# Bidirectional decayed attention, gated recurrence and top-two mixture-of-experts layer

A Trainium2 kernel in raw Bass, and a series of changes to it. Each change is traced through the code, then its result is given.

The kernel walks over four batches of 256 tokens. The vector engine runs the decay scans and gating, the scalar engine the exponentials and tanh functions, and the tensor engine the gate projections, the transposes and the router logits. While batch n is in its attention part, the ten shared-expert chunks of batch m = n - 1 are interleaved on the same three engines: the tensor engine fills a PSUM bank `c % 4`, the scalar engine writes `TG[:, c % 2, :]`, and the vector engine writes `TGG` and `ACTS`. Counting semaphores order the engines and the DMAs, with thresholds such as `m * (NSH * IC) + (c + 1)` computed from the batch and the chunk. After the batches, rows are scattered into expert slots, and 23 tiles of routed experts are computed and added into `out` by accumulating DMAs.

## The inputs

The reference program's inputs, by name, type and shape:

~~~text
x: float32 [4, 256, 256]
fside_BxSxS_0: float32 [4, 256, 256]
cond_512: float32 [4, 64]
L0_cond_w: float32 [256]
L0_cond_u: float32 [256]
L0_attn_W_in: float32 [256, 256]
L0_attn_b_in: float32 [256]
L0_attn_W_gate: float32 [256, 256]
L0_attn_b_gate: float32 [256]
L0_attn_forget_lambda: float32 [256]
L0_cond2_w: float32 [256]
L0_cond2_u: float32 [256]
L0_ffn_w_router: float32 [8, 256]
L0_ffn_wg: float32 [8, 640, 256]
L0_ffn_wu: float32 [8, 640, 256]
L0_ffn_wd: float32 [8, 256, 640]
L0_ffn_sg: float32 [2, 640, 256]
L0_ffn_su: float32 [2, 640, 256]
L0_ffn_sd: float32 [2, 256, 640]
~~~

## The kernel

This version passes the check below. Parts that the changes do not touch are left out, as marked.

~~~python
from contextlib import ExitStack
import numpy as np
import concourse.bass as bass
from concourse import mybir
ALU = mybir.AluOpType
ACT = mybir.ActivationFunctionType
F32 = mybir.dt.float32
I32 = mybir.dt.int32
U32 = mybir.dt.uint32
AX_X = mybir.AxisListType.X
P = 128
B, T, C = 4, 256, 256
TD = 64
E, NSH, I = 8, 2, 640
CC = C // P
NTOK = B * T
TT = NTOK // P
TB = T // P
IC = I // P
GU = 2 * I
WCOLS = CC * GU + IC * C
DOWN = CC * GU
NTILES = 2 * TT + E - 1
NPAD = NTILES + 1
SEG = T + 1
W1 = CC * SEG + 1
BEFORE_PROJECT = 6
BEFORE_BETA = 8
NPAR = 7 * CC
RES = 4
ROW = C + 4
LIM = 30.0
EXP_LIM = float(np.exp(np.float32(LIM)))
def build(nc, ctx, xT, fT_d, cond, params, winT, wgateT, wrT, wall, slots, out):
    def sem(name):
        return ctx.enter_context(nc.semaphore(name))
    s_const_in = sem("const_in")
    s_f0_in = sem("f0_in")
    s_frest_in = sem("frest_in")
    s_x0_in = sem("x0_in")
    s_xrest_in = sem("xrest_in")
    s_attnw_in = sem("attnw_in")
    s_shared_in = sem("shared_in")
    s_early_in = sem("early_in")
    s_late_in = sem("late_in")
    s_slots_init = sem("slots_init")
    s_out_stored = sem("out_stored")
    s_consts = sem("consts")
    s_ident_ok = sem("ident_ok")
# ... lines 50 to 159 left out
    def sb(name, shape, dt=F32):
        return ctx.enter_context(nc.sbuf_tensor("sb_" + name, shape, dt))
    WE = sb("weights", [P, E + NSH, WCOLS])
# ... lines 163 to 165 left out
    XR = sb("x2_rows", [P, TT, ROW])
    IDENT2 = sb("ident_twice", [P, P])
    BASE = sb("base_rows", [P, TB, C])
    ACTS = sb("shared_act", [P, NSH, IC, T])
    TG = sb("tanh_gate", [P, 2, T])
    TGG = sb("gate_times_tanh", [P, 2, T])
    WIN = sb("w_in", [P, 2, CC, C])
    WR = sb("w_router", [P, CC, E])
    IDENT = sb("ident", [P, P])
    TRI = sb("tri", [P, P])
    ONES = sb("ones", [P, T])
    ZROW = sb("zero_row", [P, ROW])
    COND = sb("cond", [P, B, TD])
    PAR = sb("params", [P, 96])
    XS = sb("slot_rows", [P, 2, ROW])
    XST = sb("slot_x_t", [P, 2, CC, P])
    WT = sb("slot_weight", [P, NPAD])
    WM = sb("slot_weight_tmp", [P, NPAD])
    TK = sb("slot_token", [P, NPAD])
    TI = sb("slot_token_idx", [P, 2], U32)
    LG = sb("neg_logits", [P, TT, E])
    SC = sb("scores", [P, TT, E])
    MX = sb("top8", [P, TT, E])
    IX = sb("top8_idx", [P, TT, E], U32)
    IXF = sb("top2_idx", [P, 2, TT])
    OH = sb("onehot", [P, 2, TT, E])
    SEL = sb("chosen", [P, TT, E])
    TOT = sb("tile_totals", [P, E, TT])
    INC = sb("running_totals", [P, E, TT])
    POS = sb("positions", [P, E, TT])
    CMP = sb("compare", [P, NPAD, E])
    NT = sb("tiles_of_expert", [P, E])
    CT = sb("tiles_up_to", [P, E])
    ST = sb("first_slot", [P, E])
    SLF = sb("slot_f", [P, 2 * TT])
    SLI = sb("slot_idx", [P, 2 * TT], U32)
    EJF = sb("tile_expert", [P, NPAD])
    EJI = sb("tile_expert_i", [P, NPAD], I32)
    WS = sb("weight_sum", [P, TT])
    IOE = sb("iota_e", [P, TT, E])
    IO128 = sb("iota_128", [P, E, E])
    IOJ = sb("iota_tiles", [P, NPAD, E])
    MASK = sb("scan_mask", [P, E, TT])
# ... lines 209 to 215 left out
    assert at <= 96
    def par(name, i=0, n=None):
        a, k = col[name]
        return PAR[:, a + i:a + i + (k if n is None else n)]
    late = WE[:, RES:E, :].rearrange("p e n -> p (e n)")
    used = [0]
    def carve(region, at, n):
        a = at[0]
        at[0] += n
        return region[:, a:a + n]
    EK = carve(late, used, 2 * W1).rearrange("p (k w) -> p k w", k=2)
    EU = [carve(late, used, 2 * CC * T).rearrange("p (k n) -> p k n", k=2) for _ in range(2)]
    D = [carve(late, used, W1) for _ in range(2)]
    SF = carve(late, used, 2 * W1).rearrange("p (k w) -> p k w", k=2)
    SBK = carve(late, used, 2 * W1).rearrange("p (k w) -> p k w", k=2)
    TH = carve(late, used, CC * T)
    THR = carve(late, used, CC * T)
    THI = carve(late, used, CC * T)
    AL = carve(late, used, W1)
    XB = carve(late, used, W1)
    H = carve(late, used, W1)
    BT = THR
    XA = carve(late, used, CC * NTOK).rearrange("p (c n) -> p c n", c=CC)
    FA = carve(late, used, CC * NTOK).rearrange("p (c n) -> p c n", c=CC)
# ... lines 240 to 242 left out
    SG = carve(dead, used2, I)
    GA = carve(dead, used2, I)
    GAT = carve(dead, used2, I)
    YB = carve(dead, used2, 2 * C).rearrange("p (b n) -> p b n", b=2)
    def data(w1):
        return w1[:, 1:W1].rearrange("p (c t) -> p c t", c=CC)[:, :, 0:T]
    def two(a):
        return a.rearrange("p (c t) -> p c t", c=CC)
    PS = ctx.enter_context(nc.psum_tensor("ps", [P, 8, 512], F32))
# ... lines 252 to 256 left out
    LOGC = TB * E
    CUMC, TOTC = 64, 64 + TT * E
    block = ctx.enter_context(nc.Block())
    @block.sync
    def _(sp):
        rows = "(c p) n -> p c n"
        fv, xv = fT_d.rearrange(rows, p=P), xT.rearrange(rows, p=P)
        sp.dma_start(FA[:, :, 0:T], fv[:, :, 0:T]).then_inc(s_f0_in, 16)
        sp.dma_start(XA[:, :, 0:T], xv[:, :, 0:T]).then_inc(s_x0_in, 16)
        sp.dma_start(WIN[:, 0, :, :], winT.rearrange(rows, p=P)).then_inc(s_attnw_in, 16)
        sp.dma_start(WIN[:, 1, :, :], wgateT.rearrange(rows, p=P)).then_inc(s_attnw_in, 16)
        sp.dma_start(WR[:, :, :], wrT.rearrange(rows, p=P)).then_inc(s_attnw_in, 16)
        sp.dma_start(FA[:, :, T:], fv[:, :, T:]).then_inc(s_frest_in, 16)
        sp.dma_start(XA[:, :, T:], xv[:, :, T:]).then_inc(s_xrest_in, 16)
        for j in range(NSH):
            sp.dma_start(WE[:, E + j, :], wall[E + j]).then_inc(s_shared_in, 16)
        sp.wait_ge(s_zrow, 2)
        slot_v = slots.rearrange("(j p) c -> p j c", p=P)
        sp.dma_start(slot_v, ZROW[:, :].unsqueeze(1).to_broadcast([P, NPAD, ROW])).then_inc(s_slots_init, 16)
        sp.dma_start(out[NTOK:NTOK + P, :], ZROW[:, 0:C]).then_inc(s_out_stored, 16)
        for e in range(RES):
            sp.dma_start(WE[:, e, :], wall[e]).then_inc(s_early_in, 16)
        out_v = out[0:NTOK, :].rearrange("(b t p) c -> p b t c", b=B, p=P)
        with sp.Fori(1, B) as n:
            sp.wait_ge(s_base, n)
            sp.dma_start(out_v[:, bass.ds(n - 1, 1), :, :], BASE[:, :, :].unsqueeze(1)).then_inc(s_out_stored, 16)
        sp.wait_ge(s_z1, B)
        for e in range(RES, E):
            sp.dma_start(WE[:, e, :], wall[e]).then_inc(s_late_in, 16)
        sp.wait_ge(s_base, B)
        sp.dma_start(out_v[:, B - 1, :, :], BASE[:, :, :]).then_inc(s_out_stored, 16)
        sp.wait_ge(s_rows_done, 16 * 2 * TT)
        tiles = slots.rearrange("(j p) c -> p j c", p=P)
# ... lines 290 to 299 left out
    def _(pool):
# ... lines 301 to 325 left out
        for k in range(2):
            for tt in range(TT):
                j = k * TT + tt
                g.indirect_dma_start(slots, bass.IndirectOffsetOnAxis(SLI[:, j:j + 1], axis=0),
                                     XR[:, tt, :], None).then_inc(s_rows_done, 16)
        def accumulate(t, p, first=False):
            pool.wait_ge(s_y_done, t + 1)
            if not first:
                pool.wait_ge(s_acc, 16 * t)
            pool.sem_inc(s_turn, 1)
            pool.wait_ge(s_out_stored, 16 * (B + 1))
            g.indirect_dma_start(out, bass.IndirectOffsetOnAxis(TI[:, p:p + 1], axis=0), YB[:, p, :],
                                 None, compute_op=ALU.add).then_inc(s_acc, 16)
        accumulate(0, 0, first=True)
        with pool.Fori(0, NTILES // 2) as h:
            for k in range(2):
                accumulate(2 * h + (1 + k), (1 + k) % 2)
        pool.wait_ge(s_acc, 16 * NTILES)
    def tokens(tile, n):
        return tile[:, :, n * T:(n + 1) * T] if isinstance(n, int) else tile[:, :, bass.ds(n * T, T)]
    def first(n):
        return isinstance(n, int) and n == 0
    def column(name, n, i=0):
        a, _ = col[name]
        return PAR[:, a + i + n:a + i + n + 1] if isinstance(n, int) else PAR[:, bass.ds(n + (a + i), 1)]
    @block.scalar
    def _(act):
        a = nc.scalar
        act.dma_start(PAR[:, 0:NPAR], params).then_inc(s_const_in, 16)
        act.dma_start(COND[:, :, :], cond.partition_broadcast(P)).then_inc(s_const_in, 16)
        def keys(n, n1):
            act.wait_ge(s_kmin, n1)
            a.activation(data(EK[:, 0, :]), data(EK[:, 1, :]), ACT.Exp).then_inc(s_ek, 1)
        def decays(n, n1, L):
            for cc in range(CC):
                last = a.activation(D[L][:, 1 + cc * SEG:1 + cc * SEG + T], ONES[:, :], ACT.Copy,
                                    scale=column("dec", n, (L * CC + cc) * B))
            last.then_inc((s_d0, s_d1)[L], 1)
        def exp_uk(n, n1, L):
            for cc in range(CC):
                last = a.activation(EU[L][:, 0, cc * T:(cc + 1) * T], tokens(FA, n)[:, cc, :], ACT.Exp,
                                    bias=par("u", L * CC + cc, 1))
            last.then_inc((s_eu0, s_eu1)[L], 1)
        def next_keys(n, n1):
            n2 = n + 2 if isinstance(n, int) else act.snap(n + 2)
            keys(n1, n2)
            decays(n1, n2, 0)
            exp_uk(n1, n2, 0)
        def tanh_x(n, n1):
            if first(n):
                act.wait_ge(s_x0_in, 16)
            else:
                act.wait_ge(s_xrest_in, 16)
            a.activation(two(TH), tokens(XA, n), ACT.Tanh, scale=0.5).then_inc(s_th0, 1)
        def invert(n, n1, L):
            act.wait_ge((s_den0, s_den1)[L], n1)
            if L == 1:
                act.wait_ge(s_xb0, n1)
            a.activation(Z1[:, :, :], two(EU[L][:, 0, :]), ACT.Ln).then_inc((s_ln0, s_ln1)[L], 1)
            act.wait_ge((s_ln0, s_ln1)[L], n1)
            a.activation(Z1[:, :, :], Z1[:, :, :], ACT.Exp, scale=-1.0).then_inc((s_rc0, s_rc1)[L], 1)
        def gates(n, n1):
            act.wait_ge(s_gate_r, n1)
            for cc in range(CC):
                last = a.activation(THR[:, cc * T:(cc + 1) * T], psR[:, cc * T:(cc + 1) * T], ACT.Tanh,
                                    scale=0.5, bias=par("hb", 2 + cc, 1))
            last.then_inc(s_thr, 1)
            act.wait_ge(s_thr, n1)
            for cc in range(CC):
                last = a.activation(AL[:, 1 + cc * SEG:1 + cc * SEG + T], THR[:, cc * T:(cc + 1) * T], ACT.Exp,
                                    scale=par("sc", cc, 1), bias=par("sc", cc, 1))
            last.then_inc(s_al, 1)
            act.wait_ge(s_gate_i, n1)
            for cc in range(CC):
                last = a.activation(THI[:, cc * T:(cc + 1) * T], psI[:, cc * T:(cc + 1) * T], ACT.Tanh,
                                    scale=0.5, bias=par("hb", cc, 1))
            last.then_inc(s_thi, 1)
            act.wait_ge(s_al, n1)
            a.activation(two(BT), data(AL), ACT.Square).then_inc(s_sq, 1)
            act.wait_ge(s_sq, n1)
            a.activation(BT, BT, ACT.Identity, scale=-1.0, bias=par("one")).then_inc(s_om, 1)
        def beta(n, n1):
            act.wait_ge(s_om, n1)
            a.activation(BT, BT, ACT.Sqrt, bias=par("eps")).then_inc(s_beta, 1)
        def tanh_x1(n, n1):
            act.wait_ge(s_x1, n1)
            a.activation(two(TH), X1T[:, :, :], ACT.Tanh, scale=0.5).then_inc(s_th1, 1)
        def rows(n, n1):
            act.wait_ge(s_x2t, n1)
            dst = XR[:, 2 * n:2 * n + 2, 0:C] if isinstance(n, int) else XR[:, bass.ds(2 * n, 2), 0:C]
            a.copy(dst, psR.rearrange("p (t c) -> p t c", t=TB)).then_inc(s_xr, 1)
        def base_rows(m, m1):
            act.wait_ge(s_down_done, m1)
            act.wait_ge(s_out_stored, 16 * m1)
            a.activation(BASE[:, :, :].rearrange("p t c -> p (t c)"), psB, ACT.Copy,
                         scale=0.5).then_inc(s_base, 1)
        def tanh_gate(m, c):
            act.wait_ge(s_gu_done, m * (NSH * IC) + (c + 1))
            if c >= 2:
                act.wait_ge(s_act_done, m * (NSH * IC) + (c - 1))
            a.activation(TG[:, c % 2, :], PS[:, c % 4, 0:T], ACT.Tanh, scale=0.5).then_inc(s_tg_done, 1)
        act.wait_ge(s_const_in, 32)
        a.activation(par("ew"), par("w"), ACT.Exp).then_inc(s_par0, 1)
        act.wait_ge(s_par0, 1)
        a.activation(par("dec0"), par("ew"), ACT.Exp, scale=-1.0).then_inc(s_par1, 1)
        keys(0, 1)
        act.wait_ge(s_cond_s, 1)
        a.activation(par("ctt"), par("ct"), ACT.Tanh, scale=0.5).then_inc(s_cond_t, 1)
# ... lines 434 to 436 left out
        act.wait_ge(s_ones_ok, 1)
        decays(0, 1, 0)
        exp_uk(0, 1, 0)
        decays(0, 1, 1)
        exp_uk(0, 1, 1)
        tanh_x(0, 1)
        invert(0, 1, 0)
        act.wait_ge(s_sc_ok, 1)
        gates(0, 1)
        beta(0, 1)
        invert(0, 1, 1)
        tanh_x1(0, 1)
        next_keys(0, 1)
        def batch(n, n1, m, last):
            rows(m, n)
            decays(n, n1, 1)
            exp_uk(n, n1, 1)
            tanh_x(n, n1)
            tanh_gate(m, 0)
            invert(n, n1, 0)
            for c in range(1, BEFORE_PROJECT):
                tanh_gate(m, c)
            gates(n, n1)
            for c in range(BEFORE_PROJECT, BEFORE_BETA):
                tanh_gate(m, c)
            beta(n, n1)
            invert(n, n1, 1)
            tanh_x1(n, n1)
            for c in range(BEFORE_BETA, NSH * IC):
                tanh_gate(m, c)
            if not last:
                next_keys(n, n1)
            base_rows(m, n)
        with act.Fori(1, B - 1) as n:
            n1 = act.snap(n + 1)
            batch(n, n1, act.snap(n - 1), False)
        batch(B - 1, B, B - 2, True)
        rows(B - 1, B)
        tanh_gate(B - 1, 0)
        tanh_gate(B - 1, 1)
        act.wait_ge(s_lg, B)
        a.activation(SC[:, :, :], LG[:, :, :], ACT.Exp).then_inc(s_r_e, 1)
        for c in range(2, NSH * IC):
            tanh_gate(B - 1, c)
        base_rows(B - 1, B)
        def slot_x(t, p, first):
            act.wait_ge(s_xt_done, t + 1)
            if not first:
                act.wait_ge(s_at_done, t - 1)
                act.wait_ge(s_up_done, t - 1)
            a.copy(XST[:, p, :, :].rearrange("p c n -> p (c n)"), psX).then_inc(s_xst_done, 1)
        def silu(t, p, first):
            act.wait_ge(s_gate_done, t + 1)
            if not first:
                act.wait_ge(s_ga_done, t)
            a.activation(SG, psGU[p][:, 0:I], ACT.Silu).then_inc(s_sg_done, 1)
        def act_t(t):
            act.wait_ge(s_at_done, t + 1)
            a.copy(GAT, psA).then_inc(s_att_done, 1)
        slot_x(0, 0, True)
        slot_x(1, 1, True)
        silu(0, 0, True)
        with act.Fori(0, NTILES // 2) as h:
            for k in range(2):
                t = act.snap(2 * h + (1 + k))
                p = (1 + k) % 2
                act_t(t - 1)
                slot_x(t + 1, 1 - p, False)
                silu(t, p, False)
        act_t(NTILES - 1)
    @block.vector
    def _(dve):
        v = nc.vector
        for row in (EK[:, 0, :], EK[:, 1, :], D[0], D[1], AL, XB):
            v.memset(row[:, 0:W1:SEG], 0.0)
        v.memset(par("eps"), 1e-6)
        v.memset(par("one"), 1.0)
        v.memset(ONES[:, :], 1.0).then_inc(s_ones_ok, 1)
        def key_min(n, n1):
            dve.wait_ge(s_f0_in if first(n) else s_frest_in, 16)
            v.tensor_scalar(data(EK[:, 1, :]), tokens(FA, n), LIM, None, ALU.min).then_inc(s_kmin, 1)
        key_min(0, 1)
        dve.wait_ge(s_const_in, 32)
        v.scalar_tensor_tensor(par("la"), par("lam"), -1.0, par("lam"), ALU.mult, ALU.max).then_inc(s_thr_lam, 1)
        v.tensor_reduce(par("ct"), COND[:, :, :], AX_X, ALU.add).then_inc(s_cond_s, 1)
        v.tensor_scalar(par("hb"), par("bias"), 0.5, None, ALU.mult)
        dve.wait_ge(s_cond_t, 1)
        v.tensor_scalar(par("df"), par("ctt"), 0.25, 0.75, ALU.mult, ALU.add).then_inc(s_df, 1)
        v.tensor_scalar(par("os"), par("ctt"), -0.05, -0.45, ALU.mult, ALU.add)
        dve.wait_ge(s_df, 1)
        dve.wait_ge(s_par1, 1)
        for lc in range(2 * CC):
            last = v.tensor_scalar(par("dec", lc * B, B), par("df"), par("dec0", lc, 1), None, ALU.mult)
        last.then_inc(s_decay_f, 1)
        def softplus():
            dve.wait_ge(s_par2, 1)
            v.tensor_scalar(par("lq"), par("lt"), 2.0, None, ALU.add).then_inc(s_par3, 1)
            dve.wait_ge(s_par3, 1)
            v.reciprocal(par("ls"), par("lq")).then_inc(s_par3, 1)
            dve.wait_ge(s_par3, 2)
            v.tensor_tensor(par("ls"), par("ls"), par("lt"), ALU.mult).then_inc(s_par3, 1)
            dve.wait_ge(s_par3, 3)
            v.tensor_tensor(par("ls2"), par("ls"), par("ls"), ALU.mult).then_inc(s_par3, 1)
            dve.wait_ge(s_par3, 4)
            v.tensor_scalar(par("lp"), par("ls2"), 1.0 / 17, None, ALU.mult).then_inc(s_par3, 1)
            step = 5
            for k in (15, 13, 11, 9, 7, 5, 3):
                dve.wait_ge(s_par3, step)
                v.scalar_tensor_tensor(par("lp"), par("lp"), 1.0 / k, par("ls2"), ALU.add,
                                       ALU.mult).then_inc(s_par3, 1)
                step += 1
            dve.wait_ge(s_par3, step)
            v.scalar_tensor_tensor(par("lp"), par("lp"), 1.0, par("ls"), ALU.add, ALU.mult).then_inc(s_par3, 1)
            v.tensor_scalar(par("lm"), par("lam"), 0.0, None, ALU.max).then_inc(s_par3, 1)
            dve.wait_ge(s_par3, step + 2)
            v.scalar_tensor_tensor(par("lq"), par("lp"), 2.0, par("lm"), ALU.mult, ALU.add).then_inc(s_par3, 1)
            dve.wait_ge(s_par3, step + 3)
            v.tensor_scalar(par("sc"), par("lq"), -4.0, None, ALU.mult).then_inc(s_sc_ok, 1)
        def keys(n, n1):
            dve.wait_ge(s_ek, n1)
            v.tensor_tensor(data(EK[:, 1, :]), data(EK[:, 0, :]), tokens(FA, n), ALU.mult).then_inc(s_ekv, 1)
        def euk_v(n, n1, L):
            dve.wait_ge((s_eu0, s_eu1)[L], n1)
            v.scalar_tensor_tensor(two(EU[L][:, 1, :]), two(EU[L][:, 0, :]), EXP_LIM, tokens(FA, n), ALU.min,
                                   ALU.mult).then_inc((s_euv0, s_euv1)[L], 1)
        def scans(n, n1, L, back):
            if not back:
                dve.wait_ge((s_d0, s_d1)[L], n1)
                dve.wait_ge(s_ekv, n1)
            for k in range(2):
                if back:
                    last = v.tensor_tensor_scan(SBK[:, k, ::-1], D[L][:, ::-1], EK[:, k, ::-1], 0.0,
                                                ALU.mult, ALU.add)
                else:
                    last = v.tensor_tensor_scan(SF[:, k, :], D[L], EK[:, k, :], 0.0, ALU.mult, ALU.add)
            if back:
                last.then_inc((s_sc0, s_sc1)[L], 1)
        def sums(n, n1, L):
            dve.wait_ge((s_sc0, s_sc1)[L], n1)
            for cc in range(CC):
                a0 = 1 + cc * SEG
                last = v.scalar_tensor_tensor(SF[:, :, a0:a0 + T], SBK[:, :, a0 + 1:a0 + 1 + T], D[L][:, a0:a0 + 1],
                                              SF[:, :, a0:a0 + T], ALU.mult, ALU.add)
            last.then_inc((s_fb0, s_fb1)[L], 1)
            dve.wait_ge((s_fb0, s_fb1)[L], n1)
            dve.wait_ge((s_euv0, s_euv1)[L], n1)
            v.scalar_tensor_tensor(two(EU[L][:, 0, :]), two(EU[L][:, 0, :]), EXP_LIM, data(SF[:, 0, :]), ALU.min,
                                   ALU.add).then_inc((s_sum0, s_sum1)[L], 1)
            v.tensor_tensor(two(EU[L][:, 1, :]), data(SF[:, 1, :]), two(EU[L][:, 1, :]),
                            ALU.add).then_inc((s_sum0, s_sum1)[L], 1)
            dve.wait_ge((s_sum0, s_sum1)[L], 2 * n + 1)
            v.tensor_scalar(EU[L][:, 0, :], EU[L][:, 0, :], 1e-8, None, ALU.max).then_inc((s_den0, s_den1)[L], 1)
        def gated(n, n1, L, dst, m, between=()):
            dve.wait_ge((s_rc0, s_rc1)[L], n1)
            dve.wait_ge((s_den0, s_den1)[L], n1)
            v.tensor_tensor(two(EU[L][:, 0, :]), two(EU[L][:, 0, :]), Z1[:, :, :],
                            ALU.mult).then_inc((s_t0, s_t1)[L], 1)
            dve.wait_ge((s_sum0, s_sum1)[L], 2 * n1)
            v.scalar_tensor_tensor(two(EU[L][:, 1, :]), two(EU[L][:, 1, :]), column("os", n), Z1[:, :, :],
                                   ALU.mult, ALU.mult).then_inc((s_nr0, s_nr1)[L], 1)
            for step in between[0:1]:
                step()
            dve.wait_ge((s_t0, s_t1)[L], n1)
            dve.wait_ge((s_nr0, s_nr1)[L], n1)
            v.scalar_tensor_tensor(EU[L][:, 1, :], EU[L][:, 0, :], -2.0, EU[L][:, 1, :], ALU.add,
                                   ALU.mult).then_inc((s_zp0, s_zp1)[L], 1)
            for step in between[1:2]:
                step()
            for step in between[2:3]:
                step()
            dve.wait_ge((s_th0, s_th1)[L], n1)
            dve.wait_ge((s_zp0, s_zp1)[L], n1)
            if L == 1 and m is not None:
                dve.wait_ge(s_gu_done, n * (NSH * IC))
            v.scalar_tensor_tensor(dst[:, :, :], two(TH), 1.0, two(EU[L][:, 1, :]), ALU.add,
                                   ALU.mult).then_inc((s_z0, s_z1)[L], 1)
        def attention(n, n1):
            dve.wait_ge(s_thi, n1)
            v.scalar_tensor_tensor(data(XB), two(THI), 1.0, Z1[:, :, :], ALU.add, ALU.mult).then_inc(s_xb0, 1)
            dve.wait_ge(s_xb0, n1)
            dve.wait_ge(s_beta, n1)
            v.scalar_tensor_tensor(data(XB), data(XB), 0.5, two(BT), ALU.mult, ALU.mult).then_inc(s_xb, 1)
            dve.wait_ge(s_xb, n1)
            v.tensor_tensor_scan(H, AL, XB, 0.0, ALU.mult, ALU.add).then_inc(s_h, 1)
            dve.wait_ge(s_h, n1)
            dve.wait_ge(s_x0_in if first(n) else s_xrest_in, 16)
            v.tensor_tensor(X1T[:, :, :], tokens(XA, n), data(H), ALU.add).then_inc(s_x1, 1)
        def neg_logits(n, n1):
            dve.wait_ge(s_lgt, n1)
            dst = LG[:, 2 * n:2 * n + 2, :] if isinstance(n, int) else LG[:, bass.ds(2 * n, 2), :]
            v.tensor_scalar(dst, psL[:, 0:LOGC].rearrange("p (t e) -> p t e", t=TB), -1.0, 88.0, ALU.mult,
                            ALU.min).then_inc(s_lg, 1)
        def shared_mul(m, c):
            dve.wait_ge(s_tg_done, m * (NSH * IC) + (c + 1))
            v.scalar_tensor_tensor(TGG[:, c % 2, :], TG[:, c % 2, :], 1.0, PS[:, c % 4, 0:T], ALU.add,
                                   ALU.mult).then_inc(s_tgg_done, 1)
        def shared_out(m, c):
            j, ic = divmod(c, IC)
            dve.wait_ge(s_tgg_done, m * (NSH * IC) + (c + 1))
            v.tensor_tensor(ACTS[:, j, ic, :], TGG[:, c % 2, :], PS[:, c % 4, T:2 * T],
                            ALU.mult).then_inc(s_act_done, 1)
        def shared_act(m, c):
            shared_mul(m, c)
            shared_out(m, c)
        def front(n, n1, m):
            def other(*cs):
                if m is not None:
                    for c in cs:
                        shared_act(m, c)
            keys(n, n1)
            scans(n, n1, 0, False)
            scans(n, n1, 0, True)
            if m is not None:
                neg_logits(m, n)
            euk_v(n, n1, 0)
            sums(n, n1, 0)
            other(0)
            if m is None:
                softplus()
            euk_v(n, n1, 1)
            if m is None:
                gated(n, n1, 0, Z1, None)
            else:
                gated(n, n1, 0, Z1, m, (lambda: shared_mul(m, 1), lambda: shared_out(m, 1)))
            scans(n, n1, 1, False)
            other(2, 3)
            scans(n, n1, 1, True)
            other(4, 5)
            sums(n, n1, 1)
            other(*range(6, BEFORE_BETA - 1))
            attention(n, n1)
            other(BEFORE_BETA - 1)
            if m is None:
                gated(n, n1, 1, X2T, m)
            else:
                gated(n, n1, 1, X2T, m, (lambda: shared_mul(m, 8), lambda: shared_out(m, 8),
                                         lambda: shared_mul(m, 9)))
                shared_out(m, 9)
        front(0, 1, None)
        key_min(1, 2)
        with dve.Fori(1, B - 1) as n:
            n1 = dve.snap(n + 1)
            front(n, n1, dve.snap(n - 1))
            key_min(n1, dve.snap(n + 2))
        front(B - 1, B, B - 2)
        neg_logits(B - 1, B)
        M = B - 1
        shared_act(M, 0)
        shared_act(M, 1)
        fl = "p t e -> p (t e)"
        dve.wait_ge(s_r_e, 1)
        v.tensor_scalar(SC[:, :, :], SC[:, :, :], 1.0, None, ALU.add).then_inc(s_r_e1, 1)
        dve.wait_ge(s_r_e1, 1)
        v.reciprocal(SC[:, :, :].rearrange(fl), SC[:, :, :].rearrange(fl)).then_inc(s_r_s, 1)
# ... lines 691 to 757 left out
        dve.wait_ge(s_r_ejr, 1)
        v.tensor_scalar(EJF[:, :], EJF[:, :], float(E - 1), None, ALU.min).then_inc(s_r_ejm, 1)
        dve.wait_ge(s_r_ejm, 1)
        v.tensor_copy(EJI[:, :], EJF[:, :]).then_inc(s_ej_done, 1)
# ... lines 762 to 764 left out
        def weights(t, p, loads):
            dve.wait_ge(xs[p], loads)
            c1 = (slice(t, t + 1) if isinstance(t, int) else bass.ds(t, 1))
            v.tensor_scalar(WM[:, c1], XS[:, p, C:C + 1], EJF[:, c1], XS[:, p, C + 2:C + 3], ALU.is_equal,
                            ALU.mult).then_inc(s_w0_done, 1)
            v.tensor_copy(TK[:, c1], XS[:, p, C + 3:C + 4])
            dve.wait_ge(s_w0_done, t + 1)
            v.tensor_tensor(WT[:, c1], WM[:, c1], XS[:, p, C + 1:C + 2], ALU.add).then_inc(s_w_done, 1)
        def gate_up(t, p, first):
            dve.wait_ge(s_sg_done, t + 1)
            dve.wait_ge(s_up_done, t + 1)
            if not first:
                dve.wait_ge(s_at_done, t)
            v.tensor_tensor(GA, SG, psGU[p][:, I:2 * I], ALU.mult).then_inc(s_ga_done, 1)
        def weighted(t, p, wait_acc):
            dve.wait_ge(s_dn_done, t + 1)
            if wait_acc:
                dve.wait_ge(s_acc, 16 * (t - 1))
            c1 = (slice(t, t + 1) if isinstance(t, int) else bass.ds(t, 1))
            v.tensor_scalar(YB[:, p, :], psGU[p][:, GU:GU + C], WT[:, c1], None, ALU.mult)
            v.tensor_copy(TI[:, p:p + 1], TK[:, c1]).then_inc(s_y_done, 1)
        weights(0, 0, 16)
        gate_up(0, 0, True)
        for t in (1, 2):
            weights(t, t % 2, 16 * (t // 2 + 1))
            gate_up(t, t % 2, False)
            weighted(t - 1, (t - 1) % 2, False)
        with dve.Fori(1, NTILES // 2) as h:
            for k in range(2):
                t = dve.snap(2 * h + (1 + k))
                p = (1 + k) % 2
                weights(t, p, (h + (1 + k)) * 16)
                gate_up(t, p, False)
                weighted(t - 1, 1 - p, True)
        weighted(NTILES - 1, (NTILES - 1) % 2, True)
    @block.tensor
    def _(pe):
        mm = nc.tensor.matmul
        def project(n, n1):
            pe.wait_ge(s_z0, n1)
            if first(n):
                pe.wait_ge(s_attnw_in, 48)
            else:
                pe.wait_ge(s_xr, n)
            for g, ps, done in ((1, psR, s_gate_r), (0, psI, s_gate_i)):
                for ec in range(CC):
                    for dc in range(CC):
                        last = mm(ps[:, ec * T:(ec + 1) * T], WIN[:, g, dc, ec * P:(ec + 1) * P], Z1[:, dc, :],
                                  start=(dc == 0), stop=(dc == CC - 1))
                last.then_inc(done, 1)
        def to_rows(n, n1):
            pe.wait_ge(s_z1, n1)
            pe.wait_ge(s_thi, n1)
            for tt in range(TB):
                for cc in range(CC):
                    last = nc.tensor.transpose(psR[:, tt * C + cc * P:tt * C + (cc + 1) * P],
                                               X2T[:, cc, tt * P:(tt + 1) * P], IDENT[:, :])
            last.then_inc(s_x2t, 1)
            if not first(n):
                pe.wait_ge(s_lg, n)
            for tt in range(TB):
                for cc in range(CC):
                    last = mm(psL[:, tt * E:(tt + 1) * E], X2T[:, cc, tt * P:(tt + 1) * P], WR[:, cc, :],
                              start=(cc == 0), stop=(cc == CC - 1))
            last.then_inc(s_lgt, 1)
            if not first(n):
                pe.wait_ge(s_base, n)
            for tt in range(TB):
                for cc in range(CC):
                    mm(psB[:, tt * C + cc * P:tt * C + (cc + 1) * P], X1T[:, cc, tt * P:(tt + 1) * P],
                       IDENT2[:, :], start=(tt + cc == 0), stop=False)
        def shared_gate_up(m, chunks):
            for c in chunks:
                j, ic = divmod(c, IC)
                if c >= 4:
                    pe.wait_ge(s_act_done, m * (NSH * IC) + (c - 3))
                for g in range(2):
                    for hc in range(CC):
                        a0 = hc * GU + g * I + ic * P
                        last = mm(PS[:, c % 4, g * T:(g + 1) * T], WE[:, E + j, a0:a0 + P], X2T[:, hc, :],
                                  start=(hc == 0), stop=(hc == CC - 1))
                last.then_inc(s_gu_done, 1)
        def shared_down(m):
            for j in range(NSH):
                for tt in range(TB):
                    for ic in range(IC):
                        if tt == 0:
                            pe.wait_ge(s_act_done, m * (NSH * IC) + (j * IC + ic + 1))
                        a0 = DOWN + ic * C
                        last = mm(psB[:, tt * C:(tt + 1) * C], ACTS[:, j, ic, tt * P:(tt + 1) * P],
                                  WE[:, E + j, a0:a0 + C], start=False,
                                  stop=(j + tt + ic == NSH + TB + IC - 3))
            last.then_inc(s_down_done, 1)
        pe.wait_ge(s_ident_ok, 2)
        project(0, 1)
        to_rows(0, 1)
        pe.wait_ge(s_shared_in, 16 * NSH)
        def batch(n, n1, m):
            shared_gate_up(m, range(BEFORE_PROJECT))
            project(n, n1)
            shared_gate_up(m, range(BEFORE_PROJECT, NSH * IC))
            shared_down(m)
            to_rows(n, n1)
        with pe.Fori(1, B - 1) as n:
            batch(n, pe.snap(n + 1), pe.snap(n - 1))
        batch(B - 1, B, B - 2)
        shared_gate_up(B - 1, range(IC))
        pe.wait_ge(s_r_sel, 1)
        pe.wait_ge(s_tri0, 1)
        pe.wait_ge(s_ones_ok, 1)
        sel = SEL[:, :, :].rearrange("p t e -> p e t")
        mm(psL[:, CUMC:CUMC + TT * E], TRI[:, :], sel, start=True, stop=True)
        mm(psL[:, TOTC:TOTC + TT * E], ONES[:, 0:P], sel, start=True, stop=True).then_inc(s_r_cnt, 1)
        shared_gate_up(B - 1, range(IC, NSH * IC))
        shared_down(B - 1)
        pe.wait_ge(s_ej_done, 1)
        pe.wait_ge(s_early_in, 16 * RES)
        pe.wait_ge(s_late_in, 16 * (E - RES))
        xs = (s_xs_a, s_xs_b)
        wflat = WE[:, :, :].rearrange("p e n -> p (e n)")
        def expert(t):
            c1 = (slice(t, t + 1) if isinstance(t, int) else bass.ds(t, 1))
            return pe.value_load(EJI[0:1, c1], min_val=0, max_val=E - 1)
        def slot_x(t, p, loads, first):
            pe.wait_ge(xs[p], loads)
            if not first:
                pe.wait_ge(s_xst_done, t)
            for cc in range(CC):
                last = nc.tensor.transpose(psX[:, cc * P:(cc + 1) * P], XS[:, p, cc * P:(cc + 1) * P], IDENT[:, :])
            last.then_inc(s_xt_done, 1)
        def gate_up(t, p, wait_y):
            e = expert(t)
            pe.wait_ge(s_xst_done, t + 1)
            for b0 in range(0, GU, 512):
                if b0 == 1024 and wait_y:
                    pe.wait_ge(s_y_done, t - 1)
                n = min(512, GU - b0)
                for hc in range(CC):
# ... lines 903 to 907 left out
        def act_t(t):
            pe.wait_ge(s_ga_done, t + 1)
            for ic in range(IC):
                last = nc.tensor.transpose(psA[:, ic * P:(ic + 1) * P], GA[:, ic * P:(ic + 1) * P], IDENT[:, :])
            last.then_inc(s_at_done, 1)
        def down(t, p):
            e = expert(t)
            pe.wait_ge(s_att_done, t + 1)
            for ic in range(IC):
                last = mm(psGU[p][:, GU:GU + C], GAT[:, ic * P:(ic + 1) * P],
                          wflat[:, bass.ds(e * WCOLS + (DOWN + ic * C), C)], start=(ic == 0), stop=(ic == IC - 1))
            last.then_inc(s_dn_done, 1)
# ... lines 920 to 937 left out
def kernel(x, fside_BxSxS_0, cond_512, L0_cond_w, L0_cond_u, L0_attn_W_in, L0_attn_b_in, L0_attn_W_gate,
# ... lines 939 to 942 left out
    def arr(a):
        return np.ascontiguousarray(np.asarray(a))
    def columns(*vectors):
        return arr(np.concatenate([arr(v).reshape(CC, P).T for v in vectors], axis=1))
    def weights(g, u, d):
        g, u, d = arr(g), arr(u), arr(d)
        n = g.shape[0]
        gu = np.concatenate([g.transpose(0, 2, 1), u.transpose(0, 2, 1)], axis=2)
        gu = gu.reshape(n, CC, P, GU).transpose(0, 2, 1, 3).reshape(n, P, CC * GU)
        dn = d.transpose(0, 2, 1).reshape(n, IC, P, C).transpose(0, 2, 1, 3).reshape(n, P, IC * C)
        return np.concatenate([gu, dn], axis=2)
# ... lines 954 to 966 left out
    args = {k: nc.dram_tensor(k, a.shape, mybir.dt.from_np(a.dtype), kind="ExternalInput").ap()
            for k, a in arrays.items()}
    slots = nc.dram_tensor("slots", [NPAD * P, ROW], F32, kind="Internal").ap()
    out = nc.dram_tensor("out", [NTOK + P, C], F32, kind="ExternalOutput").ap()
# ... lines 971 to 976 left out
~~~

## The check

Each version is built for the chip and then run in the instruction-level simulator with its race detector on. The run must end, and the outputs must be finite and agree with the reference within bounds. A version can fail by a data race (a PSUM bank conflict among them), a semaphore race, a deadlock, NaN or inf, wrong values, a read of memory that it has not written, or a refusal by the build. The simulator fills memory that was never written with NaN and refuses most reads of bytes that still belong to an earlier tile.

## Change 1, to the kernel above

~~~diff
--- before.py
+++ after.py
@@ -25,7 +25,7 @@
 SEG = T + 1
 W1 = CC * SEG + 1
 BEFORE_PROJECT = 6
-BEFORE_BETA = 8
+BEFORE_BETA = 7
 NPAR = 7 * CC
 RES = 4
 ROW = C + 4
@@ -602,8 +602,6 @@
                                    ALU.mult).then_inc((s_zp0, s_zp1)[L], 1)
             for step in between[1:2]:
                 step()
-            for step in between[2:3]:
-                step()
             dve.wait_ge((s_th0, s_th1)[L], n1)
             dve.wait_ge((s_zp0, s_zp1)[L], n1)
             if L == 1 and m is not None:
@@ -619,7 +617,7 @@
             dve.wait_ge(s_xb, n1)
             v.tensor_tensor_scan(H, AL, XB, 0.0, ALU.mult, ALU.add).then_inc(s_h, 1)
             dve.wait_ge(s_h, n1)
-            dve.wait_ge(s_x0_in if first(n) else s_xrest_in, 16)
+            dve.wait_ge(s_x0_in if isinstance(n, int) else s_xrest_in, 16)
             v.tensor_tensor(X1T[:, :, :], tokens(XA, n), data(H), ALU.add).then_inc(s_x1, 1)
         def neg_logits(n, n1):
             dve.wait_ge(s_lgt, n1)
@@ -663,15 +661,10 @@
             scans(n, n1, 1, True)
             other(4, 5)
             sums(n, n1, 1)
-            other(*range(6, BEFORE_BETA - 1))
+            other(*range(6, BEFORE_BETA))
             attention(n, n1)
-            other(BEFORE_BETA - 1)
-            if m is None:
-                gated(n, n1, 1, X2T, m)
-            else:
-                gated(n, n1, 1, X2T, m, (lambda: shared_mul(m, 8), lambda: shared_out(m, 8),
-                                         lambda: shared_mul(m, 9)))
-                shared_out(m, 9)
+            gated(n, n1, 1, X2T, m)
+            other(*range(BEFORE_BETA, NSH * IC))
         front(0, 1, None)
         key_min(1, 2)
         with dve.Fori(1, B - 1) as n:
~~~

Chunks 7 to 9 of the shared experts move after the second `gated` call, `BEFORE_BETA` becomes 7, and `attention` picks its `XA` wait by whether `n` is an integer. Two things are to be checked: whether `s_act_done` gets far enough for every gate-up chunk before `gated` waits on `s_gu_done`, and whether `XA` for batch `B - 1` is ordered after its load.

Before `attention`, the vector engine finishes chunk 0, chunk 1 inside the first `gated`, then `other(2, 3)`, `other(4, 5)` and `range(6, 7)`. That puts `s_act_done` at 10m + 7. Gate-up chunk c waits for 10m + c - 3, so chunk 9 asks for 10m + 6. The scalar engine issues `tanh_gate(m, 6)` after `gates` and before `beta`, so chunk 6 does not depend on `attention`. All ten gate-ups can run, and `s_gu_done` reaches 10n for the wait in `gated`. Chunks 7 to 9 follow; `tanh_gate(m, 9)` asks for 10m + 8, which chunk 7 completes.

For the peeled batch, n is the integer 3, so `attention` names `s_x0_in`, while `tokens(XA, n)` lies in `XA[:, :, T:]`, loaded with `s_xrest_in`. The loop `dve.Fori(1, B - 1)` has already run with n in a register, and there the same line waited for `s_xrest_in` at 16. One DMA fills every column from T on, so that earlier wait in the vector engine's own stream covers batch 3.

Verdict: it passes the check.

Result: the version passed the check.

## Change 2, on top of change 1

~~~diff
--- before.py
+++ after.py
@@ -24,8 +24,8 @@
 NPAD = NTILES + 1
 SEG = T + 1
 W1 = CC * SEG + 1
-BEFORE_PROJECT = 6
-BEFORE_BETA = 7
+BEFORE_PROJECT = 5
+BEFORE_BETA = 6
 NPAR = 7 * CC
 RES = 4
 ROW = C + 4
@@ -452,9 +452,9 @@
             decays(n, n1, 1)
             exp_uk(n, n1, 1)
             tanh_x(n, n1)
-            tanh_gate(m, 0)
+            tanh_gate(m, 1)
             invert(n, n1, 0)
-            for c in range(1, BEFORE_PROJECT):
+            for c in range(2, BEFORE_PROJECT):
                 tanh_gate(m, c)
             gates(n, n1)
             for c in range(BEFORE_PROJECT, BEFORE_BETA):
@@ -464,13 +464,7 @@
             tanh_x1(n, n1)
             for c in range(BEFORE_BETA, NSH * IC):
                 tanh_gate(m, c)
-            if not last:
-                next_keys(n, n1)
             base_rows(m, n)
-        with act.Fori(1, B - 1) as n:
-            n1 = act.snap(n + 1)
-            batch(n, n1, act.snap(n - 1), False)
-        batch(B - 1, B, B - 2, True)
         rows(B - 1, B)
         tanh_gate(B - 1, 0)
         tanh_gate(B - 1, 1)
@@ -513,7 +507,7 @@
         v.memset(par("one"), 1.0)
         v.memset(ONES[:, :], 1.0).then_inc(s_ones_ok, 1)
         def key_min(n, n1):
-            dve.wait_ge(s_f0_in if first(n) else s_frest_in, 16)
+            dve.wait_ge(s_f0_in if isinstance(n, int) else s_frest_in, 16)
             v.tensor_scalar(data(EK[:, 1, :]), tokens(FA, n), LIM, None, ALU.min).then_inc(s_kmin, 1)
         key_min(0, 1)
         dve.wait_ge(s_const_in, 32)
@@ -648,16 +642,16 @@
                 neg_logits(m, n)
             euk_v(n, n1, 0)
             sums(n, n1, 0)
-            other(0)
+            other(0, 1)
             if m is None:
                 softplus()
             euk_v(n, n1, 1)
             if m is None:
                 gated(n, n1, 0, Z1, None)
             else:
-                gated(n, n1, 0, Z1, m, (lambda: shared_mul(m, 1), lambda: shared_out(m, 1)))
+                gated(n, n1, 0, Z1, m, (lambda: shared_mul(m, 2), lambda: shared_out(m, 2)))
             scans(n, n1, 1, False)
-            other(2, 3)
+            other(3)
             scans(n, n1, 1, True)
             other(4, 5)
             sums(n, n1, 1)
@@ -813,14 +807,14 @@
                     last = nc.tensor.transpose(psR[:, tt * C + cc * P:tt * C + (cc + 1) * P],
                                                X2T[:, cc, tt * P:(tt + 1) * P], IDENT[:, :])
             last.then_inc(s_x2t, 1)
-            if not first(n):
+            if not isinstance(n, int):
                 pe.wait_ge(s_lg, n)
             for tt in range(TB):
                 for cc in range(CC):
                     last = mm(psL[:, tt * E:(tt + 1) * E], X2T[:, cc, tt * P:(tt + 1) * P], WR[:, cc, :],
                               start=(cc == 0), stop=(cc == CC - 1))
             last.then_inc(s_lgt, 1)
-            if not first(n):
+            if not isinstance(n, int):
                 pe.wait_ge(s_base, n)
             for tt in range(TB):
                 for cc in range(CC):
@@ -852,15 +846,14 @@
         project(0, 1)
         to_rows(0, 1)
         pe.wait_ge(s_shared_in, 16 * NSH)
-        def batch(n, n1, m):
+        with pe.Fori(1, B) as n:
+            n1 = pe.snap(n + 1)
+            m = pe.snap(n - 1)
             shared_gate_up(m, range(BEFORE_PROJECT))
             project(n, n1)
             shared_gate_up(m, range(BEFORE_PROJECT, NSH * IC))
             shared_down(m)
             to_rows(n, n1)
-        with pe.Fori(1, B - 1) as n:
-            batch(n, pe.snap(n + 1), pe.snap(n - 1))
-        batch(B - 1, B, B - 2)
         shared_gate_up(B - 1, range(IC))
         pe.wait_ge(s_r_sel, 1)
         pe.wait_ge(s_tri0, 1)
~~~

This rolls the tensor engine's batches into one loop, removes the scalar engine's batch loop and calls, shifts chunk positions, and selects several waits by integer type. Two things are to be checked: whether the scalar engine still issues, for batches 1 to `B - 1`, every increment the other engines wait on, and whether `key_min(1, 2)` reads `FA` only after the load that fills those columns.

After `next_keys(0, 1)` the scalar stream runs straight into `rows(B - 1, B)`, which waits for `s_x2t` at 4. The tensor engine raises it to 1 in `to_rows(0, 1)`, and then gate-up chunk 4 waits for `s_act_done` at 1. The vector engine's first `shared_mul` waits for `s_tg_done` at 1, raised by a `tanh_gate` behind `rows`. These three waits form a circle, but the vector engine enters it inside `front` for batch 1, behind `key_min(1, 2)`.

`FA[:, :, 0:T]` is loaded with `s_f0_in` and `FA[:, :, T:]` by another DMA with `s_frest_in`. In `key_min(1, 2)` n is the integer 1, so `isinstance(n, int)` selects `s_f0_in`, while `tokens(FA, n)` reads columns 256 to 511. The waits passed in `front(0, 1, None)` concern the parameters and batch 0's inputs and results. The Trainium skill, page "DMA: Bandwidth & Descriptors", says that only the full 16 of a DMA's increment means all its data has landed. The read of `FA`, carved from `WE`, is unordered against the second load, and this is met before the circle closes.

Verdict: it fails with a data race.

Result: the version failed with a data race.

~~~text
RaceCondition: Single-core race (core 0)
READ(sb_weights) without proper synchronization with prior op WRITE(sb_weights) that updates frest_in to 16, but this READ only waited on frest_in >= 0. The prior op is SDMA packets on HWDGE queue of SP (qSPDynamicHW) engines 0,1,2,3,4,5,6,7,8,9,10,11,12,13,14,15 (#5 on engine 0).
Prior Instruction I-57 :  SP DMACopy out=[dt.float32@sb_weights_set+26913:[[38400, 128], [1024, 2], [1, 768]]] in=[dt.float32@fT_set+256:[[1024, 128], [131072, 2], [1, 768]]] queue=qSPDynamicHW mode=Copy oob_is_err=True cce_op=AluOpType.bypass single_packet=False ant_dge_precooked=True  update:S[frest_in]+=16
[cut]
~~~

## Change 3, on top of change 1

~~~diff
--- before.py
+++ after.py
@@ -24,8 +24,8 @@
 NPAD = NTILES + 1
 SEG = T + 1
 W1 = CC * SEG + 1
-BEFORE_PROJECT = 6
-BEFORE_BETA = 7
+BEFORE_PROJECT = 5
+BEFORE_BETA = 6
 NPAR = 7 * CC
 RES = 4
 ROW = C + 4
@@ -617,7 +617,7 @@
             dve.wait_ge(s_xb, n1)
             v.tensor_tensor_scan(H, AL, XB, 0.0, ALU.mult, ALU.add).then_inc(s_h, 1)
             dve.wait_ge(s_h, n1)
-            dve.wait_ge(s_x0_in if isinstance(n, int) else s_xrest_in, 16)
+            dve.wait_ge(s_x0_in if first(n) else s_xrest_in, 16)
             v.tensor_tensor(X1T[:, :, :], tokens(XA, n), data(H), ALU.add).then_inc(s_x1, 1)
         def neg_logits(n, n1):
             dve.wait_ge(s_lgt, n1)
~~~

`BEFORE_PROJECT` drops to 5 and `BEFORE_BETA` to 6, and `attention` again waits on `s_x0_in` only for batch 0. Two things are to be checked: whether six finished chunks satisfy the tensor engine's `s_act_done` waits before the second `gated` waits on `s_gu_done`, and whether `tanh_gate(m, 5)`, now behind `gates`, can run while the vector engine waits for it.

The vector engine finishes chunk 0, chunk 1 inside the first `gated`, then `other(2, 3)` and `other(4, 5)`; `range(6, BEFORE_BETA)` is now empty. `s_act_done` stands at 10m + 6 when `attention` and the second `gated` follow. Gate-up chunk c waits for 10m + c - 3, and for chunk 9 this is 10m + 6. Six finished chunks meet it exactly, so `s_gu_done` reaches 10n with chunks 6 to 9 still unread by the vector engine.

The vector engine waits for `tanh_gate(m, 5)` in `other(4, 5)`, before `sums(n, n1, 1)`. `gates` needs `s_gate_r` and `s_gate_i` from `project`, and `project` needs `s_z0` and `s_xr`. The first `gated` and `rows` gave both earlier, and gate-up chunk 4 ahead of it needs only 10m + 1. Then chunk 5's gate-up needs 10m + 2, and `tanh_gate(m, 5)` needs 10m + 4, which `other(2, 3)` completed. Nothing here asks for `sums(n, n1, 1)` or `attention`, so the wait ends. `attention` reads later batches of `XA` behind `s_xrest_in`.

Verdict: it passes the check.

Result: the version passed the check.

## Change 4, on top of change 1

~~~diff
--- before.py
+++ after.py
@@ -617,7 +617,7 @@
             dve.wait_ge(s_xb, n1)
             v.tensor_tensor_scan(H, AL, XB, 0.0, ALU.mult, ALU.add).then_inc(s_h, 1)
             dve.wait_ge(s_h, n1)
-            dve.wait_ge(s_x0_in if isinstance(n, int) else s_xrest_in, 16)
+            dve.wait_ge(s_x0_in if first(n) else s_xrest_in, 16)
             v.tensor_tensor(X1T[:, :, :], tokens(XA, n), data(H), ALU.add).then_inc(s_x1, 1)
         def neg_logits(n, n1):
             dve.wait_ge(s_lgt, n1)
@@ -852,15 +852,14 @@
         project(0, 1)
         to_rows(0, 1)
         pe.wait_ge(s_shared_in, 16 * NSH)
-        def batch(n, n1, m):
+        with pe.Fori(1, B) as n:
+            n1 = pe.snap(n + 1)
+            m = pe.snap(n - 1)
             shared_gate_up(m, range(BEFORE_PROJECT))
             project(n, n1)
             shared_gate_up(m, range(BEFORE_PROJECT, NSH * IC))
             shared_down(m)
             to_rows(n, n1)
-        with pe.Fori(1, B - 1) as n:
-            batch(n, pe.snap(n + 1), pe.snap(n - 1))
-        batch(B - 1, B, B - 2)
         shared_gate_up(B - 1, range(IC))
         pe.wait_ge(s_r_sel, 1)
         pe.wait_ge(s_tri0, 1)
~~~

The tensor engine's peeled last batch is folded into `pe.Fori(1, B)`, and `attention` again waits on `s_xrest_in` for every batch but 0. Two things are to be checked: whether the register-valued `n` and `m` give batch `B - 1` the same semaphore thresholds as the peeled call, and whether the tensor engine's order of work still matches the peeled vector and scalar code.

In the last trip of `pe.Fori(1, B)` n is 3, `n1` is 4 and `m` is 2, the arguments of the former call `batch(B - 1, B, B - 2)`. `first(n)` is false both for a register and for the integer 3, so `project` waits for `s_z0` at 4 and `s_xr` at 3. `to_rows` waits for `s_z1` and `s_thi` at 4 and for `s_lg` and `s_base` at 3. `shared_gate_up` asks `s_act_done` for 20 + c - 3. The matmul operands are indexed by chunk and column, not by n, so the thresholds and the data are the same.

The body still issues chunks 0 to 5, `project`, chunks 6 to 9, `shared_down`, `to_rows`. The peeled `front(B - 1, B, B - 2)` completes chunks 0 to 6 before the second `gated` asks `s_gu_done` for 30; chunk 9 needs `s_act_done` at 26 and finds 27. On the scalar engine `base_rows(2, 3)` waits for `s_down_done` at 3, raised by `shared_down` before `to_rows` asks for `s_base` at 3. Each wait has its producer ahead of it.

Verdict: it passes the check.

Result: the version passed the check.
